# A change to a kernel

A Trainium2 kernel in raw Bass. Each change is traced through the code before it is run; then its result is given, and at the end why.

## The kernel

This version passes the check below. Parts that the changes do not touch are left out, as marked.

~~~python
from contextlib import ExitStack
import numpy as np
import concourse.bass as bass
from concourse import mybir
F32 = mybir.dt.float32
F32R = mybir.dt.float32r
I32 = mybir.dt.int32
U32 = mybir.dt.uint32
U8 = mybir.dt.uint8
BF16 = mybir.dt.bfloat16
ALU = mybir.AluOpType
ACT = mybir.ActivationFunctionType
AX_X = mybir.AxisListType.X
P = 128
B, S, D = 4, 512, 256
KD = D // P
J = S // P
T = B * J
# ... lines 19 to 26 left out
def layer0_attention(nc, sc, g):
    ctx = ExitStack()
    numbers = g["a_sems"] = []
    with ctx:
        def sb(name, shape, dt=F32):
            return ctx.enter_context(nc.sbuf_tensor("a_" + name, shape, dt))
        def sem(name):
            s = ctx.enter_context(nc.semaphore("a_" + name))
            numbers.append(s.num)
# ... lines 36 to 115 left out
        def uses(g_, place):
            b, s = g_ // J + 1, g_ % J
            made = []
            if s == 0 and place == 0 and 0 < b <= B:
                made += [("R", b - 1, n) for n in (2, 3)]
            if b < B:
                t = b * J
                if s == 0 and (place < 3 or b == 0):
                    made += [("qk", t + place), ("v", t + place)]
                elif s == 1:
                    made += {0: [("T", t), ("T", t + 1)], 1: [("qk", t + 3), ("v", t + 3)] if b else [], 3: [("T", t + 2), ("T", t + 3)]}.get(place, [])
                elif s >= 2:
                    n = 2 * PLACES * (s - 2) + 2 * place
                    made += [("f", b) + f for f in FEATURES[n:n + 2]]
                if s == 3 and place == 3:
                    made += [("R", b, n) for n in (0, 1)]
            return made
# ... lines 133 to 139 left out
        for g_ in STEPS:
            for place in range(PLACES):
                for use in uses(g_, place):
                    USE[use] = len(BY_NUMBER)
                    BY_NUMBER.append(use)
# ... lines 145 to 694 left out
def experts(nc, top, g, layer):
    C = layer + 1
# ... lines 697 to 700 left out
    with ctx:
        def sb(name, shape, dt=F32):
            return ctx.enter_context(nc.sbuf_tensor("f%d_%s" % (layer, name), shape, dt))
        def sem(name):
            return ctx.enter_context(nc.semaphore("f%d_%s" % (layer, name)))
# ... lines 706 to 716 left out
        def load_expert(eng, e):
            if e >= 1:
                eng.wait_ge(w_loaded, 32 * e)
            eng.dma_start(w1[:, e * KD * F:(e + 1) * KD * F], g["L%d_ffn_w1" % layer][e]).then_inc(w_loaded, 16)
            eng.dma_start(w2[:, e * KF * D:(e + 1) * KF * D], g["L%d_ffn_w2" % layer][e]).then_inc(w_loaded, 16)
# ... lines 722 to 745 left out
def dispatch(nc, g, layer, source, target, tile_expert, gates, gather, load_expert, b1, b2, lncols, b_loaded):
    C = layer + 1
    N = T * C
    NT = tiles_of(C)
    PARTS = 4
    NP = N // PARTS
    COUNTS, RANKS, PLACED = 0, 1, 2
    PS, LG, ones = g["PS"], g["LG"], g["ones"]
    ctx = ExitStack()
    with ctx:
        def sb(name, shape, dt=F32):
            return ctx.enter_context(nc.sbuf_tensor("d%d_%s" % (layer, name), shape, dt))
        def sem(name):
            s = ctx.enter_context(nc.semaphore("d%d_%s" % (layer, name)))
            g["e_sems"][layer].append(s.num)
            return s
        before = sb("before", [P, P], BF16)
# ... lines 763 to 770 left out
        number = sb("number", [P, N])
        limits = sb("limits", [P, T])
        less = sb("less", [P, E])
        again = sb("again", [P, E, N + 1])
# ... lines 775 to 779 left out
        oh = sb("oh", [P, (N + 1) * E], BF16)
        ex = sb("ex", [P, T, E])
        gd = sb("gd", [P, T])
        cum = sb("cum", [P, E, N + 1])
# ... lines 784 to 786 left out
        base = sb("base", [P, E, N])
        at = sb("at", [P, E, N])
        slotf = sb("slotf", [P, N])
        slot = sb("slot", [P, N], I32)
        tile_of = sb("tile_of", [P, N], I32)
        place_of = sb("place_of", [P, N], I32)
        in_tile = sb("in_tile", [P, N, NT], BF16)
        here = sb("here", [P, N, P], BF16)
        names = sb("names", [P, N, 2, NT], BF16)
# ... lines 796 to 800 left out
        oh_ready, counted, ranked = sem("oh_ready"), sem("counted"), sem("ranked")
# ... lines 802 to 808 left out
        def _(sp):
# ... lines 810 to 821 left out
            sp.dma_start(b1[:], g["L%d_ffn_b1" % layer]).then_inc(b_loaded, 16)
            sp.dma_start(b2[:], g["L%d_ffn_b2" % layer]).then_inc(b_loaded, 16)
        @block.gpsimd
        def _(pool):
# ... lines 826 to 842 left out
            nc.gpsimd.iota(spare_i[:], [[P, NT]], base=(N + 1) * P, channel_multiplier=1).then_inc(more_consts, 1)
            nc.gpsimd.iota(token_i[:], [[1, 1]], base=0, channel_multiplier=1).then_inc(more_consts, 1)
            nc.gpsimd.tensor_scalar(number[:], iotaf[:, 0:N], 1.0, None, ALU.add).then_inc(more_consts, 1)
# ... lines 846 to 863 left out
        def _(dve):
# ... lines 865 to 890 left out
            dve.wait_ge(counted, 1)
            flat = lambda a: a[:].rearrange("p e n -> p (e n)")
            link(nc.vector.tensor_tensor_scan(flat(cum), flat(again), PS[:, COUNTS, 0:(N + 1) * E], 0.0, ALU.mult, ALU.add))
            link(nc.vector.tensor_tensor(more[:], cum[:, :, N:N + 1].to_broadcast([P, E, T]),
# ... lines 895 to 897 left out
            link(nc.vector.scalar_tensor_tensor(base[:], tend[:, 0:E, None].to_broadcast([P, E, N]), float(P), cum[:, :, 0:N],
                                                ALU.mult, ALU.add))
            dve.wait_ge(ranked, 1)
            link(nc.vector.tensor_tensor(at[:], PS[:, RANKS, 0:N * E].rearrange("p (e n) -> p e n", e=E), base[:], ALU.add))
# ... lines 902 to 907 left out
            nc.vector.tensor_tensor(in_tile[:], tile_of[:, :, None].to_broadcast([P, N, NT]),
                                    iota[:, None, 0:NT].to_broadcast([P, N, NT]), ALU.is_equal).then_inc(in_tile_ready, 1)
            for q in range(PARTS):
# ... lines 911 to 913 left out
                if q == 0:
                    dve.wait_ge(in_tile_ready, 1)
                    nc.vector.tensor_tensor(names[:, :, 0, :], in_tile[:], number[:, :, None].to_broadcast([P, N, NT]), ALU.mult)\
# ... lines 917 to 938 left out
        def _(pe):
            pe.wait_ge(consts, 5)
            pe.wait_ge(oh_ready, 1)
            nc.tensor.matmul(PS[:, COUNTS, 0:(N + 1) * E], all_ones[:], by_expert, start=True, stop=True).then_inc(counted, 1)
            nc.tensor.matmul(PS[:, RANKS, 0:N * E], before[:], by_expert[:, :, 1:], start=True, stop=True).then_inc(ranked, 1)
            pe.wait_ge(tokens_named, 1)
            pe.wait_ge(tiles_named, 1)
            for q in range(PARTS):
                pe.wait_ge(here_ready, q + 1)
                for m in range(q * NP, (q + 1) * NP):
                    mm = nc.tensor.matmul(PS[:, PLACED, 0:2 * NT], here[:, m, :],
                                          names[:, m].rearrange("p i j -> p (i j)"), start=(m == 0), stop=(m == N - 1))
            mm.then_inc(all_placed, 1)
def multiply(nc, g, layer, w1, w2, b1, b2, lncols, target, tile_expert, xin, xin_loaded, gather, load_expert,
             w_loaded, b_loaded, load_results):
    C = layer + 1
# ... lines 955 to 962 left out
    with ctx:
        def sb(name, shape, dt=F32):
            return ctx.enter_context(nc.sbuf_tensor("m%d_%s" % (layer, name), shape, dt))
        def sem(name):
            s = ctx.enter_context(nc.semaphore("m%d_%s" % (layer, name)))
            g["e_sems"][layer].append(s.num)
# ... lines 969 to 1112 left out
def collect(nc, g, layer, gates, room, yg, loaded, GROUP, load_results):
    C = layer + 1
# ... lines 1115 to 1117 left out
    with ctx:
        def sb(name, shape, dt=F32):
            return ctx.enter_context(nc.sbuf_tensor("c%d_%s" % (layer, name), shape, dt))
        def sem(name):
            s = ctx.enter_context(nc.semaphore("c%d_%s" % (layer, name)))
            g["e_sems"][layer].append(s.num)
# ... lines 1124 to 1216 left out
    at = (-(-g["S2"] // P) - half // D) * D
# ... lines 1218 to 1229 left out
def layer1_attention(nc, top, g):
    ctx = ExitStack()
    with ctx:
        def sb(name, shape, dt=F32):
            return ctx.enter_context(nc.sbuf_tensor("l1_" + name, shape, dt))
        def sem(name):
            return ctx.enter_context(nc.semaphore("l1_" + name))
# ... lines 1237 to 1265 left out
        CT = -(-S2 // P)
# ... lines 1267 to 1377 left out
        def _(act):
# ... lines 1379 to 1422 left out
            def weigh_to(grp, made, end):
                for part in range(made, end):
                    weigh(grp, part)
                return max(made, end)
# ... lines 1427 to 1430 left out
            for grp in range(J - 1):
                made = 0
                for u in range(USES):
# ... lines 1434 to 1438 left out
                    made = weigh_to(grp, made, min(made + (0 if u < 2 else 3 if u < 6 else 2), 16 if u < 6 else 24 if u < 10 else 32))
# ... lines 1440 to 1470 left out
        def _(dve):
# ... lines 1472 to 1526 left out
            def score(grp, i, product):
                s, t = PAIRS[i]
                if i in POOL_PAIRS:
                    k = POOL_PAIRS.index(i)
# ... lines 1531 to 1535 left out
            def own(i):
                return i - sum(p < i for p in POOL_PAIRS)
# ... lines 1538 to 1549 left out
            for grp in range(J):
                product = {}
                for i in range(B * B + 1):
                    for m in {0: (0, 1), 1: (2, 3), 3: (4,), 4: (5,), 6: (6,), 8: (7,)}.get(i, ()) if grp >= 1 else ():
# ... lines 1554 to 1563 left out
                    if i >= 1:
                        score(grp, i - 1, product.get(i - 1))
# ... lines 1566 to 1699 left out
                    if s + 1 < B:
                        turn_out(grp, s + 1)
                    project(grp, s)
                if grp + 1 < J:
                    for u in range(VF, USES):
                        fill(grp + 1, u)
HX, HDX = 8, 64
PX = HX * HDX
PAIRS_X = HX // 2
def layer1_cross(nc, top, g):
    S2 = g["S2"]
    KEYS = S2 + S
    CT = -(-S2 // P)
    LAST = S2 - (CT - 1) * P
    KT = -(-KEYS // P)
    QN = 256
    SPAN = 2 * QN
    UB = PAIRS_X * (S // QN)
    UNITS = B * UB
    NG = 5
    EDGES = [0, 4, 8, 11, 14, KT]
    TILES = [range(EDGES[i], EDGES[i + 1]) for i in range(NG)]
    PIECES = [(0, 2), (2, 4), (4, 6), (6, 8), (8, 10), (10, 11), (11, 13), (13, 14), (14, 16), (16, KT)]
    NPC = len(PIECES)
    LOWERED = [sum(b <= e for a, b in PIECES) for e in EDGES[1:]]
    SUMS = 9
    SUMMED = [1, 3, 5, 6, SUMS]
    RB, ACC, AVB, MB = 4, 5, 6, 7
    ctx = ExitStack()
    with ctx:
        def sb(name, shape, dt=F32):
            return ctx.enter_context(nc.sbuf_tensor("x_" + name, shape, dt))
        def sem(name):
            return ctx.enter_context(nc.semaphore("x_" + name))
        PS, X, LG, ident, ones = g["PS"], g["X"], g["LG"], g["ident"], g["ones"]
        wv, wo, most = g["x_wv"], g["x_wo"], g["x_most"]
        wq = sb("wq", [P, KD, PX])
        wk = sb("wk", [P, KD, PX])
        wg = sb("wg", [P, KD, E])
        cols = sb("cols", [P, 4 * KD + 1])
        mask8 = sb("mask8", [P, B * KT], U8)
        maskf = sb("maskf", [P, B * KT])
        NS = CT + J
        bn, mv, ve, rs = sb("bn", [P, NS, 6]), sb("mv", [P, NS, 2]), sb("ve", [P, NS]), sb("rs", [P, NS])
        nmu, shift = sb("nmu", [P, NS]), sb("shift", [P, NS])
        bn2, mv2, ve2, rs2 = sb("bn2", [P, J, 6]), sb("mv2", [P, J, 2]), sb("ve2", [P, J]), sb("rs2", [P, J])
        nmu2, shift2 = sb("nmu2", [P, J]), sb("shift2", [P, J])
        ln = sb("ln", [P, J, D])
        kvT = sb("kvT", [P, 2, KD, KT * P])
        latT = sb("latT", [P, KD, S])
        ks = sb("ks", [P, KT * P])
        qs = sb("qs", [P, 2, S])
        vs = sb("vs", [P, 2, KT, 2 * HDX])
        pt = sb("pt", [P, 2, KT, SPAN])
        total2 = sb("total2", [P, 2, SPAN])
        total = sb("total", [P, SPAN])
        nm = sb("nm", [P, 2, SPAN // P])
        rb = sb("rb", [P, QN])
        o = sb("o", [P, PAIRS_X, S])
        x5T = sb("x5T", [P, 2, KD, P])
        w_loaded, mask_loaded, cx_loaded = sem("w_loaded"), sem("mask_loaded"), sem("cx_loaded")
        cols_loaded, wk_loaded, wq_loaded = sem("cols_loaded"), sem("wk_loaded"), sem("wq_loaded")
        consts, mask_ready = sem("consts"), sem("mask_ready")
        stats_ready, eps_added, rs_ready, ln_ready = sem("stats_ready"), sem("eps_added"), sem("rs_ready"), sem("ln_ready")
        negated, shift_ready, gated = sem("negated"), sem("shift_ready"), sem("gated")
        chain = sem("chain")
        ring_done, moved, read = sem("ring_done"), sem("moved"), sem("read")
        s_done, s_moved, s_most = sem("s_done"), sem("s_moved"), sem("s_most")
        t_done, nm_ready, m_done, lowered, exp_done = sem("t_done"), sem("nm_ready"), sem("m_done"), sem("lowered"), sem("exp_done")
        summed, av_done, o_ready = sem("summed"), sem("av_done"), sem("o_ready")
        last_out, last_read, last_turned = sem("last_out"), sem("last_read"), sem("last_turned")
        last_moved, last_logits, LG_ready = sem("last_moved"), sem("last_logits"), sem("LG_ready")
        mv2_ready, eps2_added, rs2_ready, x5_ready = sem("mv2_ready"), sem("eps2_added"), sem("rs2_ready"), sem("x5_ready")
        negated2, shift2_ready = sem("negated2"), sem("shift2_ready")
        block = ctx.enter_context(nc.Block(no_gpsimd_drain=True))
        SLOTS = range(-1, UNITS + 1)
        FIRST = 10
        STATS_DONE = {(0, 0): 1}
        for b in range(1, B):
            for part in range(2):
# ... lines 1780 to 1786 stand in the diff
        def exists(u):
            return 0 <= u < UNITS
        CGROUPS = [("ctx", t, min(4, CT - t)) for t in range(0, CT, 4)] + [("lat", 0, J)]
        def turns(b, i):
            return [("N", b, i, k) for k in range(KD)]
        def uses(s, gi):
            made = []
            if s == -1:
                if gi == 0:
                    for i in range(len(CGROUPS) - 1):
                        made += turns(0, i)
                    made += [("K", 0, 0, c) for c in range(PURE)] + turns(0, len(CGROUPS) - 1)
                    made += [("q", 0, 0)] + [("K", 0, 0, c) for c in range(PURE, NG)]
                return made
            b, i = s // UB, s % UB
            p = i // 2
            if exists(s):
                if i % 2 == 0:
                    made += [("K", b, p, NG - 1)] if gi == 0 and s > 0 else []
                    made.append(("V", b, p, gi))
                else:
# ... lines 1808 to 1821 stand in the diff
        def lead(s, gi):
            return [use for use in uses(s, gi)[:1] if s >= 0 and use[0] in "qKV"]
        def trail(s, gi):
            return uses(s, gi)[len(lead(s, gi)):]
        BY_ACT = "NqKVx"
        USE, MOVED, READ, BY_NUMBER = {}, {}, {}, []
        for s in SLOTS:
            for gi in range(NG):
                for use in uses(s, gi):
                    USE[use] = len(BY_NUMBER)
                    BY_NUMBER.append(use)
                    kept = MOVED if use[0] in BY_ACT else READ
                    kept[use] = len(kept) + 1
        EARLY_BANKS = (RB, AVB, MB)
        EARLY_USES = len(uses(-1, 0))
        def bank(use):
            n = USE[use]
            return PS[:, EARLY_BANKS[n % 3] if n < EARLY_USES else RB, :]
        def before(n):
            return n - 3 if n < EARLY_USES else n - 1
        def released(eng, use):
            if use[0] in BY_ACT:
                eng.wait_ge(moved, MOVED[use])
            else:
                eng.wait_ge(read, READ[use])
        def last_turn(b):
            return ("N", b, len(CGROUPS) - 1, KD - 1)
        def width(t0, nt):
            return min(S2, (t0 + nt) * P) - t0 * P
        def key_cols(c):
            return slice(EDGES[c] * P, EDGES[c + 1] * P)
        def piece_of(t):
            return next(k for k, (lo, hi) in enumerate(PIECES) if lo <= t < hi)
        def scores_at(u, t):
            k = piece_of(t)
            first = 2 * ((u * NPC + k) % 2)
            at = t - PIECES[k][0]
            return first, slice(at * QN, (at + 1) * QN)
        def moved_before(m):
            return m // NPC * KT + PIECES[m % NPC][1]
        def context_tile(i):
            n = 2 * P1 // D
            return g["x_cx"][i // n][0:P if i < CT - 1 else LAST, i % n, :]
        def source(b, i):
            if i < CT:
                np_ = P if i < CT - 1 else LAST
                rows = context_tile(i)
                return rows, rows, np_
            return X[:, b * J + i - CT, :], ln[:, i - CT, :], P
        @block.sync
        def _(sp):
            sp.dma_start(cols[:], g["L1_xattn_cols"]).then_inc(cols_loaded, 16)
            sp.dma_start(wk[:], g["L1_xattn_Wk"]).then_inc(wk_loaded, 16)
            sp.dma_start(wq[:], g["L1_xattn_Wq"]).then_inc(wq_loaded, 16)
            sp.dma_start(mask8[:], g["mask"]).then_inc(mask_loaded, 16)
            for dst, src in ((wv, "L1_xattn_Wv"), (wo, "L1_xattn_Wout"), (wg[:], "L1_ffn_gate")):
                sp.dma_start(dst, g[src]).then_inc(w_loaded, 16)
            def store_rows(b):
                sp.wait_ge(x5_ready, J * (b + 1))
                first, n = b * J, J if b + 1 < B else J - 1
                sp.dma_start(g["xr1"][(first + 1) * P:(first + 1 + n) * P, :].rearrange("(t p) d -> p t d", p=P),
                             X[:, first:first + n, :]).then_inc(g["xr1_stored"], 16)
                if b + 1 == B:
                    sp.dma_start(g["xr1"][0:P, :], X[:, T - 1, :]).then_inc(g["xr1_stored"], 16)
            for b in range(1, B):
                sp.wait_ge(ring_done, USE[("N", b - 1, len(CGROUPS) - 2, KD - 1)] + 1)
                load_rows(sp, g, b, cx_loaded)
                if b >= 2:
                    store_rows(b - 2)
            store_rows(B - 2)
            store_rows(B - 1)
            sp.wait_ge(w_loaded, 16 * 3)
            sp.wait_ge(cx_loaded, 48 * (B - 1))
        @block.gpsimd
        def _(pool):
            def rstd(b, part):
                n = STATS_DONE[b, part]
                pool.wait_ge(stats_ready, n)
                at = slice(CT if b == 0 else FIRST * part, FIRST if part == 0 and b >= 1 else NS)
                nc.gpsimd.tensor_scalar(ve[:, at], mv[:, at, 1], LN_EPS, None, ALU.add).then_inc(eps_added, 1)
                nc.gpsimd.tensor_scalar(nmu[:, at], mv[:, at, 0], -1.0, None, ALU.mult).then_inc(negated, 1)
                pool.wait_ge(eps_added, n)
                if b >= 1:
                    pool.wait_ge(ln_ready, b * NS - CT)
# ... lines 1906 to 1923 left out
            def add_up(u, k):
                tile = pt[:, u % 2]
                pool.wait_ge(exp_done, u * NG + (1, 2, 2, 3, 4, 4, 5, 5, 5)[k])
# ... lines 1927 to 1931 left out
                elif k == 7:
                    if u >= 1:
                        pool.wait_ge(av_done, u * NG)
# ... lines 1935 to 1939 left out
            for s in SLOTS:
                b, i = s // UB, s % UB
                for gi in range(NG):
# ... lines 1943 to 1946 left out
                    for u, ks_ in ((s - 2, {0: (4, 5), 1: (6, 7, 8)}), (s - 1, {1: (0,), 2: (1, 2), 3: (3,)})):
                        if exists(u) and u < UNITS - 1:
                            for k in ks_.get(gi, ()):
# ... lines 1950 to 1954 left out
            pool.wait_ge(av_done, u * NG)
            nc.gpsimd.tensor_tensor(total[:], total2[:, 0, :], total2[:, 1, :], ALU.add).then_inc(summed, 1)
            for half in range(2):
                at = slice(2 * half, 2 * half + 2)
                pool.wait_ge(mv2_ready, J * (B - 1) + 2 * half + 2)
                nc.gpsimd.tensor_scalar(ve2[:, at], mv2[:, at, 1], LN_EPS, None, ALU.add).then_inc(eps2_added, 1)
                pool.wait_ge(eps2_added, B + half)
                nc.gpsimd.tensor_tensor(rs2[:, at], ve2[:, at], g["mhalf"][:].to_broadcast([P, 2]), ALU.pow).then_inc(rs2_ready, 1)
        @block.scalar
        def _(act):
            def move(use):
                act.wait_ge(ring_done, USE[use] + 1)
                src = bank(use)
                if use[0] == "N":
                    _, b, i, k = use
                    kind, t0, nt = CGROUPS[i]
                    if kind == "lat":
                        dst, wd, at = latT[:, k, :], S, 2 * KD
                    else:
                        wd, at = width(t0, nt), 0
                        dst = kvT[:, b % 2, k, t0 * P:t0 * P + wd]
                    ins = nc.scalar.activation(dst, src[:, 0:wd], ACT.Identity, bias=cols[:, at + KD + k:at + KD + k + 1],
                                               scale=cols[:, at + k:at + k + 1])
                elif use[0] == "q":
                    ins = nc.scalar.mul(qs[:, use[2] % 2, :], src, HDX ** -0.5)
                elif use[0] == "K":
                    at = key_cols(use[3])
                    ins = nc.scalar.copy(ks[:, at], src[:, 0:at.stop - at.start])
                elif use[0] == "V":
                    ts = TILES[use[3]]
                    ins = nc.scalar.copy(vs[:, use[2] % 2, ts.start:ts.stop, :],
                                         src[:, 0:len(ts) * 2 * HDX].rearrange("p (t d) -> p t d", t=len(ts)))
                else:
                    _, b, half = use
                    if (b, half) > (0, 0):
                        act.wait_ge(ring_done, USE[("L", b - 1, 1) if half == 0 else ("L", b, 0)] + 1)
                    ins = nc.scalar.copy(x5T[:].rearrange("p j k n -> p (j k n)"), src)
                ins.then_inc(moved, 1)
                if use[0] == "N" and use == last_turn(use[1]):
                    gate(use[1])
            def gate(b):
                act.wait_ge(moved, MOVED[last_turn(b)])
                for k in range(KD):
                    ins = nc.scalar.activation(kvT[:, b % 2, k, S2:KEYS], latT[:, k, :], ACT.Copy, scale=cols[:, 4 * KD:4 * KD + 1])
                ins.then_inc(gated, 1)
            def normalise(b, i):
                src, dst, np_ = source(b, i)
                if i in (0, FIRST):
                    act.wait_ge(shift_ready, STATS_DONE[b, i // FIRST])
                nc.scalar.activation(dst, src, ACT.Identity, bias=shift[0:np_, i:i + 1], scale=rs[0:np_, i:i + 1])\
                    .then_inc(ln_ready, 1)
            def exponent(u, c):
                act.wait_ge(lowered, u * NPC + LOWERED[c])
                p_ = pt[:, u % 2, EDGES[c]:EDGES[c + 1], :]
                nc.scalar.activation(p_, p_, ACT.Exp).then_inc(exp_done, 1)
            act.wait_ge(cols_loaded, 16)
            for s in SLOTS:
                if s == 0:
                    act.wait_ge(mask_ready, 1)
                for gi in range(NG):
                    for use in lead(s, gi):
                        if not (exists(s if gi else s - 1) and trail(s, gi)):
                            move(use)
                    if gi == 0 and exists(s - 2):
                        exponent(s - 2, NG - 1)
                    for use in trail(s, gi):
                        if use[0] in BY_ACT:
                            move(use)
                    if exists(s):
                        b = s // UB
                        for t in TILES[gi]:
                            act.wait_ge(s_done, s * NPC + piece_of(t) + 1)
                            if t == TILES[gi].start and exists(s - 2):
                                act.wait_ge(av_done, (s - 2) * NG + gi + 1)
                                act.wait_ge(summed, (s - 2) * SUMS + SUMMED[gi])
                            first, half = scores_at(s, t)
                            nc.scalar.activation(pt[:, s % 2, t, :].rearrange("p (h n) -> p h n", h=2),
                                                 PS[:, first:first + 2, half], ACT.Identity,
                                                 bias=maskf[:, b * KT + t:b * KT + t + 1]).then_inc(s_moved, 1)
                    ahead = s + (gi + 1) // NG, (gi + 1) % NG
                    if exists(s) and s // UB + 1 < B:
                        at = s % UB * NG + gi
# ... lines 2037 to 2043 stand in the diff
                            act.wait_ge(shift2_ready, b)
                        x = X[:, (b - 1) * J + j, :]
                        nc.scalar.activation(x, x, ACT.Identity, bias=shift2[:, j:j + 1], scale=rs2[:, j:j + 1])\
                            .then_inc(x5_ready, 1)
                    if exists(s) and trail(*ahead):
                        for use in lead(*ahead):
                            move(use)
                    if gi > 0 and exists(s - 1):
                        exponent(s - 1, gi - 1)
            exponent(UNITS - 1, NG - 1)
            for half in range(2):
                act.wait_ge(last_turned, half + 1)
                if half == 0:
                    act.wait_ge(ring_done, USE[("L", B - 2, 1)] + 1)
                else:
                    act.wait_ge(last_logits, 1)
                nc.scalar.copy(x5T[:].rearrange("p j k n -> p (j k n)"), PS[:, FINAL_TURN[half], :]).then_inc(last_moved, 1)
        @block.vector
        def _(dve):
            n = [0]
            def token(ins):
                n[0] += 1
                ins.then_inc(chain, 1)
                return n[0]
            def link(ins):
                dve.wait_ge(chain, token(ins))
            def stats(b, i):
                src, _, np_ = source(b, i)
                if i == 0:
                    dve.wait_ge(cx_loaded, 48 * b)
                    if b >= 1:
                        dve.wait_ge(shift_ready, STATS_DONE[b - 1, 1 if b >= 2 else 0])
                return token(nc.vector.bn_stats(bn[0:np_, i, :], src))
            def aggregate(b, i, after):
                _, _, np_ = source(b, i)
                dve.wait_ge(chain, after)
                ins = nc.vector.bn_aggr(mv[0:np_, i, :], bn[0:np_, i, :])
                if i == NS - 1 or b >= 1 and i == FIRST - 1:
                    ins.then_inc(stats_ready, 1)
            def normalise(b, i):
                src, dst, np_ = source(b, i)
                if i == CT:
                    dve.wait_ge(rs_ready, STATS_DONE[b, 0])
                nc.vector.tensor_scalar(dst, src, mv[0:np_, i, 0:1], rs[0:np_, i:i + 1], ALU.subtract, ALU.mult)\
                    .then_inc(ln_ready, 1)
            def taken(use):
                src = bank(use)
                dve.wait_ge(ring_done, USE[use] + 1)
                if use[0] == "O":
                    _, b, half = use
                    for i in range(2):
                        j = 2 * half + i
                        x = X[:, b * J + j, :]
                        ins = nc.vector.tensor_tensor(x, src[:, i * D:(i + 1) * D], x, ALU.add)
                        if i == 0:
                            first = token(ins)
                    ins.then_inc(read, 1)
                    for i in range(2):
                        j = 2 * half + i
                        if i == 0:
                            dve.wait_ge(chain, first)
                        else:
                            dve.wait_ge(read, READ[use])
                        link(nc.vector.bn_stats(bn2[:, j, :], X[:, b * J + j, :]))
                        nc.vector.bn_aggr(mv2[:, j, :], bn2[:, j, :]).then_inc(mv2_ready, 1)
                else:
                    first = use[1] * J + 2 * use[2]
                    nc.vector.tensor_copy(LG[:, first:first + 2, :], src[:, 0:2 * E].rearrange("p (j e) -> p j e", e=E))\
                        .then_inc(read, 1)
            latest = {}
            def highest(u, t):
                n = u * KT + t
                dve.wait_ge(s_moved, n + 1)
                tile, acc = pt[:, u % 2, t, :], PS[:, ACC, :]
                if n >= 1:
                    dve.wait_ge(s_most, n)
                if t == 0:
                    ins = nc.vector.tensor_copy(acc, tile)
                elif t < KT - 1:
                    ins = nc.vector.tensor_tensor(acc, tile, acc, ALU.max)
                else:
                    if u >= 1:
                        dve.wait_ge(t_done, u)
                    ins = nc.vector.tensor_tensor(most[:], tile, acc, ALU.max)
                ins.then_inc(s_most, 1)
            def high(u):
                dve.wait_ge(t_done, u + 1)
                nc.vector.reduce_max(nm[:, u % 2, :], PS[:, MB, :].rearrange("p (j n) -> p j n", n=P), AX_X).then_inc(nm_ready, 1)
            def lower(u, k):
                if k == 0:
                    dve.wait_ge(m_done, u + 1)
                at = slice(*PIECES[k])
                p_ = pt[:, u % 2, at, :]
                nc.vector.tensor_tensor(p_, p_, PS[:, MB, None, :].to_broadcast([P, at.stop - at.start, SPAN]),
                                        ALU.subtract).then_inc(lowered, 1)
            def weighted(u):
                b, p, hq = unit(u)
                avb = FINAL_AVB if u == UNITS - 1 else AVB
                dve.wait_ge(av_done, u * NG + NG)
                link(nc.vector.reciprocal(rb[:], PS[:, avb, QN:2 * QN]))
                if b >= 1 and u % UB == 0:
                    dve.wait_ge(ring_done, USE[("O", b - 1, 1)] + 1)
# ... lines 2146 to 2152 stand in the diff
                aggregate(0, i, counted[0, i])
            for i in range(CT, NS):
                normalise(0, i)
            dve.wait_ge(mask_loaded, 16)
            nc.vector.tensor_scalar(maskf[:], mask8[:], -1e30, None, ALU.mult).then_inc(mask_ready, 1)
            for s in SLOTS:
                b, i = s // UB, s % UB
                for gi in range(NG):
# ... lines 2161 to 2181 stand in the diff
                    x = X[:, (B - 1) * J + 2 * half + i, :]
                    nc.vector.tensor_tensor(x, PS[:, FINAL_OUT[half], i * D:(i + 1) * D], x, ALU.add).then_inc(last_read, 1)
                for i in range(2):
                    j = 2 * half + i
                    dve.wait_ge(last_read, 2 * half + i + 1)
                    link(nc.vector.bn_stats(bn2[:, j, :], X[:, (B - 1) * J + j, :]))
                    nc.vector.bn_aggr(mv2[:, j, :], bn2[:, j, :]).then_inc(mv2_ready, 1)
            def last_norm(half):
                dve.wait_ge(rs2_ready, B + half)
                for j in (2 * half, 2 * half + 1):
                    x = X[:, (B - 1) * J + j, :]
                    nc.vector.tensor_scalar(x, x, mv2[:, j, 0:1], rs2[:, j:j + 1], ALU.subtract, ALU.mult).then_inc(x5_ready, 1)
            def last_choice(half):
                dve.wait_ge(last_logits, half + 1)
                first = (B - 1) * J + 2 * half
                nc.vector.tensor_copy(LG[:, first:first + 2, :],
                                      PS[:, FINAL_LOGITS[half], 0:2 * E].rearrange("p (j e) -> p j e", e=E)).then_inc(LG_ready, 1)
            last_residual(0)
            weighted(UNITS - 1)
            last_norm(0)
            last_residual(1)
            last_choice(0)
            last_norm(1)
            last_choice(1)
            dve.wait_ge(LG_ready, 2)
        @block.tensor
        def _(pe):
            def fill(use):
                n = USE[use]
                if before(n) >= 0:
                    released(pe, BY_NUMBER[before(n)])
                out = bank(use)
                kind = use[0]
                if kind == "N":
                    _, b, i, k = use
                    group, t0, nt = CGROUPS[i]
                    if b == 0 and group == "ctx":
                        pe.wait_ge(g["x_normal_first"], t0 + nt)
                    else:
                        pe.wait_ge(ln_ready, b * NS - CT + (NS if group == "lat" else t0 + nt))
                    for t in range(nt):
                        if group == "lat":
                            src, np_ = ln[:, t, k * P:(k + 1) * P], P
                        else:
                            np_ = P if t0 + t < CT - 1 else LAST
                            src = context_tile(t0 + t)[:, k * P:(k + 1) * P]
                        mm = nc.tensor.transpose(out[:, t * P:t * P + np_], src, ident[0:np_, 0:np_])
                elif kind == "q":
                    _, b, p = use
                    released(pe, last_turn(b))
                    if b == 0:
                        pe.wait_ge(wq_loaded, 16)
                    for k in range(KD):
                        mm = nc.tensor.matmul(out, wq[:, k, p * P:(p + 1) * P], latT[:, k, :], start=(k == 0), stop=(k == KD - 1))
                elif kind == "K":
                    _, b, p, c = use
                    if (b, p) == (0, 0):
                        pe.wait_ge(wk_loaded, 16)
                    if b >= 1 or c >= PURE:
                        pe.wait_ge(gated, b + 1)
                    else:
                        released(pe, ("N", 0, c, KD - 1))
                    at = key_cols(c)
                    for k in range(KD):
                        mm = nc.tensor.matmul(out[:, 0:at.stop - at.start], wk[:, k, p * P:(p + 1) * P], kvT[:, b % 2, k, at],
                                              start=(k == 0), stop=(k == KD - 1))
                elif kind == "V":
                    _, b, p, c = use
                    pe.wait_ge(gated, b + 1)
                    for i, t in enumerate(TILES[c]):
                        for k in range(KD):
                            mm = nc.tensor.matmul(out[:, i * P:(i + 1) * P], kvT[:, b % 2, k, t * P:(t + 1) * P],
                                                  wv[:, k, p * P:(p + 1) * P], start=(k == 0), stop=(k == KD - 1))
                elif kind == "O":
                    _, b, half = use
                    pe.wait_ge(o_ready, (b + 1) * UB)
                    for i in range(2):
                        j = 2 * half + i
                        for p in range(PAIRS_X):
                            mm = nc.tensor.matmul(out[:, i * D:(i + 1) * D], o[:, p, j * P:(j + 1) * P], wo[:, p, :],
# ... lines 2262 to 2285 left out
            for s in SLOTS:
                if s == 0:
                    pe.wait_ge(w_loaded, 16 * 3)
                for gi in range(NG):
                    def weigh(u):
                        b, p, hq = unit(u)
                        pe.wait_ge(exp_done, u * NG + gi + 1)
# ... lines 2293 to 2301 left out
                        if gi == NG - 1:
# ... lines 2303 to 2307 left out
                    def scores():
# ... lines 2309 to 2311 left out
                        for t in TILES[gi]:
                            k = piece_of(t)
                            m = s * NPC + k
# ... lines 2315 to 2323 left out
                    def turned(u):
                        pe.wait_ge(s_most, u * KT + KT)
                        if u >= 1:
                            pe.wait_ge(lowered, u * NPC)
# ... lines 2328 to 2343 left out
                    if exists(s - 2):
                        weigh(s - 2)
                    if gi == 0 and exists(s - 1):
# ... lines 2347 to 2349 left out
                    if exists(s):
                        scores()
                    if gi == 0 and exists(s - 1):
# ... lines 2353 to 2357 left out
            for gi in range(NG):
                pe.wait_ge(exp_done, u * NG + gi + 1)
# ... lines 2360 to 2374 left out
            mm.then_inc(av_done, NG)
# ... lines 2376 to 2392 left out
def expert_inputs(a, layer, names):
    w1, b1, w2, b2 = (a["L%d_ffn_%s" % (layer, n)] for n in names)
    pre = "L%d_ffn_" % layer
# ... lines 2396 to 2530 left out
~~~

## The check

Each version is built for the chip and then run in the instruction-level simulator with its race detector on. The run must end, and the outputs must be finite and agree with the reference within bounds. A version can fail by a data race, a semaphore race, a deadlock, NaN or inf, wrong values, a read of memory that it has not written, or a refusal by the build. The simulator fills memory that was never written with NaN and refuses most reads of bytes that still belong to an earlier tile. The race detector takes semaphore waits and drains, with what follows from them, as order. Queue order serves between TensorE's matmuls and transposes, except in the row-tile case below; on another engine it does not order a compute instruction's write after an earlier compute instruction's read, whatever the distance. It also counts as data races, when nothing orders them, two engines on one PSUM bank and 32-partition quadrant, reads included; two matmuls from different row tiles of one tiling mode into one bank and quadrant; and two Pool instructions in which different Q7 cores both read or both write the same 16 partitions, the cores being counted from each operand's start partition. A wait on an engine's compute instruction covers its earlier compute instructions. Most reads of SBUF or PSUM bytes last written under another tensor's name are refused, padding included.

## Change 1, to the kernel above

~~~diff
--- before.py
+++ after.py
@@ -1780,7 +1780,7 @@
                 STATS_DONE[b, part] = len(STATS_DONE) + 1
         FINAL_AVB, FINAL_OUT, FINAL_TURN, FINAL_LOGITS = 2, (RB, 0), (1, 3), (ACC, AVB)
         POOLED = 10
-        TURN_SLOT = 5
+        TURNS = [(4, 4)] + [(5, gi) for gi in range(NG)] + [(6, gi) for gi in range(1, NG)]
         PURE = sum(e <= S2 // P for e in EDGES[1:])
         def unit(u):
             return u // UB, u % UB // 2, u % 2
@@ -1808,14 +1808,13 @@
                     nb, np_ = (b, p + 1) if p + 1 < PAIRS_X else (b + 1, 0)
                     if nb < B:
                         made.append(("K", nb, np_, gi - 1) if gi >= 1 else ("q", nb, np_))
-                at = (i - TURN_SLOT) * NG + gi
-                if b + 1 < B and 0 <= at < KD * len(CGROUPS):
-                    made.append(("N", b + 1) + divmod(at, KD))
+                if b + 1 < B and (i, gi) in TURNS:
+                    made.append(("N", b + 1) + divmod(TURNS.index((i, gi)), KD))
             if b >= 1:
                 if i == 2 and gi in (2, 4):
                     made.append(("O", b - 1, gi // 2 - 1))
-                if (i, gi) in ((4, 3), (4, 4)):
-                    made.append(("x" if gi == 3 else "L", b - 1, 0))
+                if (i, gi) in ((4, 1), (4, 3)):
+                    made.append(("x" if gi == 1 else "L", b - 1, 0))
                 if (i, gi) in ((7, 1), (7, 3)):
                     made.append(("x" if gi == 1 else "L", b - 1, 1))
             return made
@@ -2037,7 +2036,7 @@
                         k = at - 11 if at < 11 + FIRST else at - 14
                         if 0 <= k < NS and (at < 11 + FIRST or k >= FIRST):
                             normalise(s // UB + 1, k)
-                    j = {21: 0, 22: 1, 31: 2, 32: 3}.get(s % UB * NG + gi)
+                    j = {19: 0, 20: 1, 31: 2, 32: 3}.get(s % UB * NG + gi)
                     if UB <= s < UNITS and j is not None:
                         b = s // UB
                         if j == 0:
@@ -2146,7 +2145,21 @@
                 nc.vector.tensor_tensor(o[:, p, hq * QN:(hq + 1) * QN], PS[:, avb, 0:QN], rb[:], ALU.mult).then_inc(o_ready, 1)
             dve.wait_ge(consts, 2)
             counted = {}
-            STATS = {k if k < FIRST else k + 5: (k,) for k in range(NS)}
+            COUNTS = {1: {(0, 0): 2, (0, 1): 1, (0, 2): 1, (0, 3): 1, (1, 0): 3, (1, 1): 1, (1, 2): 1,
+                          (3, 0): 3, (3, 1): 1, (3, 2): 1, (4, 0): 2}}
+            for b in range(2, B):
+                COUNTS[b] = {(-1, 0): 2, (-1, 1): 1, (-1, 2): 1, (0, 0): 2, (0, 1): 1, (1, 0): 2, (1, 1): 1,
+                             (3, 0): 2, (3, 1): 1, (3, 2): 1, (4, 0): 2, (4, 1): 1}
+            pending = []
+            def measure(s, gi):
+                for b, k in pending:
+                    aggregate(b, k, counted[b, k])
+                pending.clear()
+                for b in range(1, B):
+                    for _ in range(COUNTS[b].get((s - (b - 1) * UB, gi), 0)):
+                        k = sum(at[0] == b for at in counted)
+                        counted[b, k] = stats(b, k)
+                        pending.append((b, k))
             for i in range(CT, NS):
                 counted[0, i] = stats(0, i)
             for i in range(CT, NS):
@@ -2161,21 +2174,22 @@
                     if exists(s - 1):
                         if gi == 0:
                             high(s - 1)
-                        for k in {1: range(0, 3), 2: range(3, 6), 3: range(6, 8), 4: range(8, 10)}.get(gi, ()):
+                        for k in {1: range(0, 3), 2: range(3, 6), 3: range(6, 8), 4: range(8, 9)}.get(gi, ()):
                             lower(s - 1, k)
+                    if gi == 0:
+                        measure(s, 0)
                     if gi == NG - 1 and exists(s - 2):
                         weighted(s - 2)
+                    if gi == NG - 1 and exists(s - 1):
+                        lower(s - 1, NPC - 1)
                     for use in uses(s, gi):
                         if use[0] not in BY_ACT:
                             taken(use)
                     if exists(s):
                         for t in TILES[gi]:
                             highest(s, t)
-                    if exists(s) and b + 1 < B:
-                        for k in STATS.get(i * NG + gi, ()):
-                            counted[b + 1, k] = stats(b + 1, k)
-                        for k in STATS.get(i * NG + gi - 1, ()):
-                            aggregate(b + 1, k, counted[b + 1, k])
+                    if gi > 0:
+                        measure(s, gi)
             def last_residual(half):
                 dve.wait_ge(last_out, half + 1)
                 for i in range(2):
~~~

### Trace

1. The hunks, in order.
 - `TURNS` replaces `TURN_SLOT`: it places the ring uses `("N", b+1, ...)`, which write `kvT` and `latT`.
 - In `uses`, N follows `TURNS`. `x` half 0 moves from (4,3) to (4,1), and `L` half 0 from (4,4) to (4,3), in bank RB with `x5T` and `LG`.
 - Scalar: the x5 normalise of j=0,1 moves from 21, 22 to 19, 20, touching `X`, `shift2_ready` and `x5_ready`.
 - Vector: `COUNTS`, `pending` and `measure` replace `STATS`, touching `bn`, `mv`, `chain`, `stats_ready` and `cx_loaded`.
 - Vector loop: `lower(s-1, 9)` moves behind `weighted(s-2)`, and `measure` runs at every `gi`.

2. Sizes. `TURNS` has 1+5+4 = 10 entries, and `divmod(.., KD)` with KD=2 gives groups 0..4. `COUNTS[1]` sums to 10+7 = 17. `COUNTS[2]` and `COUNTS[3]` sum to 4+3+3 = 10, then 4+1+2 = 7, again 17. S2 is not printed. The old window covered `KD * len(CGROUPS)` entries across slots 5 and 6, and `PIECES` allows (16, KT) at most two tiles in 512 columns. CT=13, NS=17, KT=17 and five CGROUPS fit all of these. Were NS 18, one tile would lack stats; no printed line says so, and all three tables agree on 17.

3. N uses against layer norm. Scalar normalises k=0..9 at 11..20 and k=10..16 at 24..30. New positions are group 0 at 24, 25; group 1 at 26, 27; group 2 at 28, 29; group 3 at 31, 32; lat at 33, 34. Group 0 for b=1 waits `ln_ready` 17-13+4 = 8, reached by k=3 at 14. Group 2 needs k=11 (at 25), group 3 needs k=12 (at 26), and lat needs k=16 (at 30). Each is earlier in Scalar's own stream, so no wait there looks forward.

4. Can the earlier N at (4,4) overwrite live `kvT`? It writes `kvT[(b+1) % 2]`, last read by K and V of batch b-1. Those fills end in that batch's slot 6. TensorE issues later ring uses after them and matmuls complete in order, so `act.wait_ge(ring_done, USE[use] + 1)` orders the write. `latT` is written at (6,3) and (6,4) as before; the last `q` of batch b is at (5,0).

5. Ring order. Every engine derives its numbers from `uses`, so `USE`, `MOVED` and `READ` follow the change. (4,1), (4,3) and (4,4) have V as `lead` and x, L or N as `trail`. Scalar takes the lead at the end of the preceding `gi` under `exists(s) and trail(*ahead)`, and skips it at home under the matching condition: once each. (6,0) keeps K as lead and V as trail. The placement of TensorE's fills is left out.

6. `x` half 0. Rows j=0,1 are normalised at the ends of (3,4) and (4,0), and x follows at (4,1); formerly (4,1), (4,2), then (4,3). The distance is the same. `x5T` is rewritten only after `ring_done` for `("L", b-1, 1)`, and L at (4,3) still follows x. Half 1 at (7,1) waits for `("L", b, 0)`, now earlier.

7. Does `act.wait_ge(shift2_ready, b)` at (3,4) close a cycle? Its data come from O half 1, taken by Vector at (2,4). Pool computes `shift2` at a place among the lines left out. Pool through (3,3) needs `exponent(s-1, 2)`, issued by Scalar at (3,3), hence ready. Pool's `add_up` k=4 at (4,0) needs `exponent(s-2, 3)`, which Scalar issues after this wait at (3,4). So the wait is live if Pool makes `shift2` before the `add_up` calls of (4,0), and would hang if later. The four hidden lines stand before the `add_up` loop. Old Scalar needed the value at (4,1). The printed lines show no cycle; this remains open.

8. `measure` by hand. For b=1, (0,0) issues k=0,1; at (0,1) both are aggregated, then k=2 is issued. k=9 is issued at (1,2) and aggregated at (1,3)=8, formerly 10. For b=2, s=7 gives key (-1,0): k=0,1; k=9 comes at (1,1), aggregated at (1,2). Part 1: k=16 at (4,0) for b=1, aggregated at 21; at (4,1) for b=2,3, aggregated at 22, as before. `stats_ready` therefore rises in `STATS_DONE` order, and neither part starts before the previous one is complete. `pending` is drained at the next `gi`, as calls occur at all five. Each aggregate waits its own `chain` token, and Vector is strict FIFO.

9. Early stats for b=2 at s=7. `cx_loaded` 96 needs SP's load after N(1, 3, 1), at slot 6 gi 2: already past. For b=3 at s=15, SP first passes `store_rows(0)`, needing `x5_ready` 4, given by Scalar at slot 14 gi 2. N(2, 3, 1) is at that same position. Neither depends on Vector's slot 15, so no cycle.

10. Does early `bn` or `mv` overwrite an unfinished read? Same-engine order would not suffice for Vector. `dve.wait_ge(shift_ready, STATS_DONE[b - 1, 1 if b >= 2 else 0])` is 3 for b=2, and Pool signals it after the last aggregate of batch 1 and after its reads of `mv`. That closes both arrays. The context rows are covered by the DMA wait, and Scalar's in-place normalise follows `shift_ready` of the new batch.

11. `lower` split. LOWERED is [2,4,6,8,10]. `exponent(s-1, 3)` at `gi` 4 needs 8 pieces, done at `gi` 3. Piece 9 is wanted only by `exponent(s-1, 4)` and the transposes at slot s+1. `weighted(s-2)` needs TensorE's last product, which needs `lowered` (s-2)*10+10, raised in slot s-1. No loop. At s=UNITS both branches still run, and at s=1 only `lower` does; pieces keep the order 0..9.

12. Operands are unchanged in shape and memory, and no buffer is added. The local `b` in `measure` leaves the outer loop's `b` alone.

13. Weighing: no printed line yields a fault. The riskiest new access is `bn_stats` of batch b one slot early into `bn`, closed by the `shift_ready` wait in step 10. The residual doubt is Pool's unseen place for `shift2` in step 7, which could hang. The forecast is a pass.

Verdict before the run: it passes the check (chance of passing: 80 in 100).

### Result

The version passed the check. It also gave the right result on a Trainium2 chip.

## Why change 1 passed

A near version deadlocked:

~~~text
DeadlockException: Deadlock detected!
simulate(): machine quiescent with 10 timeline(s) still parked — deadlock:
  Core 0: ACT waits for PL, PL waits for DVE, DVE waits for ACT.
  Core 0: ACT is stuck at I-12779 (Activation, kernel.py:2003): x_shift_ready (Sem244) is 1 and must be >= 2. PL I-11696 (TensorTensor, kernel.py:1909) would add 1, but comes 5 instructions after I-11689, where PL is stuck; 5 more instructions would add to it.
[cut]
~~~

From that version to this one:

~~~diff
--- before.py
+++ after.py
@@ -2175,7 +2175,8 @@
                         if gi == 0:
                             high(s - 1)
-                            measure(s, 0)
                         for k in {1: range(0, 3), 2: range(3, 6), 3: range(6, 8), 4: range(8, 9)}.get(gi, ()):
                             lower(s - 1, k)
+                    if gi == 0:
+                        measure(s, 0)
                     if gi == NG - 1 and exists(s - 2):
                         weighted(s - 2)
~~~

The easiest place to break is the call for the first slot. `COUNTS[1]` starts with `(0, 0): 2`, while at `s == 0` `exists(s - 1)` is false. The separate guard `if gi == 0:` before `measure(s, 0)` makes that call happen. The counts then run 2+1+1+1+3+1+1 = 10: k=9 is issued at (1,2) and aggregated at (1,3), position 8. ScalarE first needs the result at position 11.

The near version called `measure(s, 0)` under `if exists(s - 1)`, so two statistics of batch 1 were lost. Only 8 existed after (1,2); k=9 came at (3,0), to be aggregated at (3,1), position 16. At position 11 ScalarE waits for `shift_ready` 2, the message's "is 1 and must be >= 2". Pool, which would add it, waits for Vector: likely `stats_ready` 2. Vector waits for ScalarE: likely `s_moved` in `highest` of slot 2. That is the printed cycle. Even beyond it, batch 1 would have had 15 of its 17 statistics, so k=16 would never have been aggregated.

The deciding rule comes from the code: the table's keys must all be visited, and k=9 must be aggregated before the wait at position 11. The message confirms it.

The trace in hindsight. The forecast was right. Step 8 decided it: it issued k=0,1 at (0,0) and counted k=9 to an aggregate at position 8. It did not test that the call at s=0 stands outside `exists(s - 1)`, the very line the near version lacked, and step 13 named another access as riskiest. Step 7 rested on left-out Pool lines for `shift2`; the result settles that this wait does not hang. NS = 17 in step 2 was inferred from tables, since S2 is not printed, and the pass fits it. Step 5 left TensorE's fill placement unseen; the pass shows no fault there in the simulator, and the chip run gave the right result.

To carry over. When work scheduled by a table of (slot, group) keys moves into a pipelined loop, check that each key's call is reached under its guards, the first slot above all, and that the running count reaches its signalling index before the consumer's wait.
